# A change to a kernel

A Trainium2 kernel in Tile for eight cores. Each change is traced through the code before it is run; then its result is given, and at the end why.

## The inputs

From the reference program:

~~~python
kernel_name = 'mk_adj_resnorm_d2_adj_r2_4d058d'
~~~

The reference program's inputs, by name, type and shape, before any split over the cores:

~~~text
x: bfloat16 [3327, 256]
adj: bfloat16 [3327, 3327]
L0_gnn_Wks: bfloat16 [8, 256, 64]
L0_gnn_Wqs: bfloat16 [8, 256, 64]
L0_gnn_Wvs: bfloat16 [8, 256, 64]
L0_gnn_Wo: bfloat16 [8, 64, 256]
L1_gnn_W_sa: bfloat16 [256, 256]
L1_gnn_a_sa: bfloat16 [1, 512]
L1_gnn_W_gcnb: bfloat16 [256, 256]
L1_gnn_b_gcnb: bfloat16 [256]
L1_gnn_Wa: bfloat16 [1, 512]
L1_gnn_ba: bfloat16 [1]
L1_gnn_Wb: bfloat16 [1, 512]
L1_gnn_bb: bfloat16 [1]
~~~

## The kernel

This version passes the check below.

~~~python
import concourse.bass as bass
from concourse import mybir
F32 = mybir.dt.float32
BF = mybir.dt.bfloat16
ACTF = mybir.ActivationFunctionType
ALU = mybir.AluOpType
RG = [list(range(8))]
N = 3327
D = 256
Q = 416
NT = 26
EYE = 1.0078125
EB = 22
POOL_MASKS = (3, 7, 11, 15, 19, 23, 98, 101)
LO, HI = 1e-20, 1e30
FE = mybir.ALL_ENGINES
QB = [(0, 128), (128, 128), (256, 128), (384, 32)]
def input_shard_spec():
    return {}
def kernel(tc, ins, outs):
    nc = tc.nc
    x, adj, out = ins["x"], ins["adj"], outs[0]
    Wq, Wk, Wv, Wo = (ins["L0_gnn_W" + s] for s in ("qs", "ks", "vs", "o"))
    pool = tc.sbuf_pool(name="sb", bufs=1)
    psp = tc.psum_pool(name="ps", bufs=1)
    epool = tc.sbuf_pool(name="ep", bufs=1)
    with pool as sb, psp as ps, epool as ep:
        sched = tc.manual_schedule()
        sched.__enter__()
        pid = nc.sync.partition_id()
        pidv = nc.vector.partition_id()
        xq = sb.tile([128, 3, D], BF, name="xq")
        xq3 = sb.tile([32, D], BF, name="xq3")
        wq = sb.tile([128, 2, 8, 64], BF, name="wq")
        wk = sb.tile([128, 2, 8, 64], BF, name="wk")
        wv = sb.tile([128, 2, 8, 64], BF, name="wv")
        wo = sb.tile([128, 4, D + 8], BF, name="wo")
        xl = sb.tile([128, 2, D], BF, name="xl")
        arow = [(sb, ep)[k // 2].tile([104, 3328], BF, tag=("z", "u")[k // 2], bufs=2, name=f"arow{k}") for k in range(4)]
        arow3 = sb.tile([32, 3328], BF, tag="t3", name="arowl")
        blk = sb.tile([128, 3, 128], BF, name="blk")
        last = (pid * 2911 + 6) // 7 + 415
        def load_w(eng, w, src, h0, h1):
            for c in range(2):
                eng.dma_start(out=w[:, c, h0:h1], in_=src[h0:h1, c * 128:(c + 1) * 128, :].rearrange("h p k -> p h k"))
        for k in range(4):
            nc.vector.memset(arow[k][:, N:3328], 0.0)
        nc.vector.memset(arow3[:, N:3328], 0.0)
        load_w(nc.scalar, wk, Wk, 0, 2)
        load_w(nc.scalar, wv, Wv, 0, 2)
        nc.sync.dma_start(out=xq[:], in_=x[bass.ds(pid * Q, 384), :].rearrange("(b p) d -> p b d", p=128))
        nc.sync.dma_start(out=xq3[0:31, :], in_=x[bass.ds(pid * Q + 384, 31), :])
        nc.sync.dma_start(out=xq3[31:32, :], in_=x[bass.ds(last, 1), :])
        def load_adj(k):
            n = 103 if k == 3 else 104
            nc.sync.dma_start(out=arow[k][0:n, 0:N], in_=adj[bass.ds(pid * Q + 104 * k, n), :])
        load_adj(0)
        load_adj(1)
        ident = sb.tile([128, 128], BF, name="ident")
        eyec = sb.tile([128, 128], BF, name="eyec")
        ones = sb.tile([128, 128], BF, name="ones")
        identf = sb.tile([128, 128], F32, name="identf")
        epst = sb.tile([128, 1], F32, name="epst")
        s_all = sb.tile([128, 4, 13], F32, name="s_all")
        nc.gpsimd.memset(ident[:], 0.0)
        nc.gpsimd.affine_select(out=ident[:], in_=ident[:], pattern=[[-1, 128]], compare_op=ALU.not_equal, fill=1.0, base=0, channel_multiplier=1)
        load_w(nc.gpsimd, wq, Wq, 0, 2)
        for r in range(8):
            n = 31 if r == 7 else 32
            nc.gpsimd.dma_start(out=xl[(r % 4) * 32:(r % 4) * 32 + n, r // 4, :], in_=x[Q * r + 384:Q * r + 384 + n, :])
        nc.gpsimd.dma_start(out=xl[127:128, 1, :], in_=x[N - 1:N, :])
        nc.vector.memset(ones[:], 1.0)
        nc.vector.memset(epst[:], 1e-5)
        mhalf = sb.tile([128, 1], F32, name="mhalf")
        nc.vector.memset(mhalf[:], -0.5)
        warm = sb.tile([128, 1], BF, name="warm")
        nc.scalar.activation(warm[:], epst[:], ACTF.Exp)
        nc.vector.tensor_scalar_mul(eyec[:], ident[:], EYE)
        nc.vector.tensor_copy(identf[:], ident[:])
        sel = sb.tile([128, 2], F32, name="sel")
        sel4 = sb.tile([128, 1], F32, name="sel4")
        for h in range(2):
            nc.vector.tensor_tensor(out=sel[:, h:h + 1], in0=identf[:, 32 * h:32 * h + 1], in1=identf[:, 64 + 32 * h:65 + 32 * h], op=ALU.add)
        nc.vector.tensor_tensor(out=sel4[:], in0=sel[:, 0:1], in1=sel[:, 1:2], op=ALU.add)
        def spsum(dt=F32, n=512, name="s"):
            return ps.tile([128, 2, n], dt, tag="s", bufs=3, name=name)
        flip = [0]
        def bank(dt=F32, name="bk"):
            flip[0] ^= 1
            return ps.tile([128, 512 if dt == F32 else 1024], dt, tag=("o", "sm")[flip[0]], bufs=1, name=name)
        def cp(eng, dst, src):
            (eng.copy if eng is nc.scalar else eng.tensor_copy)(dst, src)
        wps = bank(name="warmps")
        for i in range(34):
            nc.tensor.matmul(wps[:, 0:128], lhsT=ones[:], rhs=ones[:], start=True, stop=True)
        xqT = sb.tile([128, 2, Q], BF, name="xqT")
        xlT = sb.tile([128, 2, D], BF, name="xlT")
        for c in range(2):
            pt = spsum(BF, 1024)
            for b in range(3):
                nc.tensor.transpose(pt[:, 0, 128 * b:128 * b + 128], xq[:, b, 128 * c:128 * c + 128], ident[:])
            nc.tensor.transpose(pt[:, 0, 384:416], xq3[:, 128 * c:128 * c + 128], ident[0:32, 0:32])
            cp((nc.vector, nc.scalar)[c], xqT[:, c, :], pt[:, 0, 0:Q])
        qTs = sb.tile([128, 4, Q], BF, name="qT")
        qT = [qTs[:, p] for p in range(4)]
        kvs = [sb.tile([128, 768], BF, name=f"kvs{p}") for p in range(4)]
        kvs0 = kvs[0]
        kv = sb.tile([128, 4, 8, 768], BF, name="kv")
        kvg = [kv[:, p] for p in range(4)]
        kl = sb.tile([128, 4, D], BF, name="kl")
        vl = sb.tile([128, 4, D], BF, name="vl")
        def proj(dst, w, p, src, n, eng):
            t = bank()
            for c in range(2):
                nc.tensor.matmul(t[:, 0:n], lhsT=w[:, c, 2 * p:2 * p + 2, :].rearrange("p h k -> p (h k)"), rhs=src[:, c, 0:n], start=(c == 0), stop=(c == 1))
            cp(eng, dst, t[:, 0:n])
        proj(kvs0[:, 0:384], wk, 0, xqT, 384, nc.vector)
        t = bank()
        for b in range(3):
            for c in range(2):
                nc.tensor.matmul(t[:, 128 * b:128 * b + 128], lhsT=xqT[:, c, 128 * b:128 * b + 128], rhs=wv[:, c, 0:2].rearrange("p h k -> p (h k)"), start=(c == 0), stop=(c == 1))
        cp(nc.scalar, kvs0[:, 384:768], t[:, 0:384])
        cc_cm = tc.collective(replica_groups=RG, shared_outs=kvg, sems=5)
        cc = cc_cm.__enter__()
        incs = []
        def bc(i, dst, src, pat="R p f -> S p R f"):
            incs.append((i, cc.remote_dma_broadcast_einops(dst, src, remote_sem=cc.sems[i], repeat=pat), dst))
        bc(0, kvg[0][:, :, 0:384], kvs0[:, 0:384])
        bc(1, kvg[0][:, :, 384:768], kvs0[:, 384:768])
        nc.vector.tensor_copy(arow[2][0:1, 0:1], kvs0[0:1, 767:768])
        load_adj(2)
        load_adj(3)
        nc.sync.dma_start(out=arow[3][103:104, 0:N], in_=adj[bass.ds(last, 1), :])
        for w, src in ((wk, Wk), (wv, Wv), (wq, Wq)):
            load_w(nc.sync, w, src, 2, 8)
        nc.sync.dma_start(out=arow3[0:31, 0:N], in_=adj[bass.ds(pid * Q + 384, 31), :])
        nc.sync.dma_start(out=arow3[31:32, 0:N], in_=adj[bass.ds(last, 1), :])
        for b in range(3):
            nc.sync.dma_start(out=blk[:, b, :], in_=adj[bass.ds(pid * Q + 128 * b, 128), bass.ds(pid * Q + 128 * b, 128)])
        nc.sync.dma_start(out=wo[:, :, 0:D], in_=Wo[:, :, :].flatten().rearrange("(c p o) -> p c o", p=128, o=D))
        wsa = sb.tile([128, 2, D], BF, name="wsa")
        wgb = sb.tile([128, 2, 258], BF, name="wgb")
        asab = sb.tile([128, 2, D], BF, name="asab")
        w8 = sb.tile([128, 2, 8], BF, name="w8")
        w4, w4l = w8[:, :, 0:4], w8[:, :, 4:8]
        brow = sb.tile([1, 258], BF, name="brow")
        nc.sync.dma_start(out=wsa[:], in_=ins["L1_gnn_W_sa"][:, :].rearrange("(c p) o -> p c o", p=128))
        nc.sync.dma_start(out=wgb[:, :, 0:256], in_=ins["L1_gnn_W_gcnb"][:, :].rearrange("(c p) o -> p c o", p=128))
        with nc.allow_non_contiguous_dma(reason="small vectors"):
            for i, w in enumerate(("Wa", "Wb")):
                v = ins["L1_gnn_" + w][0, :].rearrange("(s c p) -> p s c", p=128, c=2)
                nc.sync.dma_start(out=wgb[:, :, 256 + i], in_=v[:, 0, :])
                nc.sync.dma_start(out=w4[:, :, 2 + i], in_=v[:, 1, :])
        nc.sync.dma_start(out=asab[:].rearrange("p a b -> p (a b)"), in_=ins["L1_gnn_a_sa"][0:1, :].to_broadcast([128, 512]))
        nc.sync.dma_start(out=brow[:, 0:256], in_=ins["L1_gnn_b_gcnb"][:].rearrange("(a b) -> a b", a=1))
        nc.sync.dma_start(out=brow[:, 256:257], in_=ins["L1_gnn_ba"][:].rearrange("(a b) -> a b", a=1))
        nc.sync.dma_start(out=brow[:, 257:258], in_=ins["L1_gnn_bb"][:].rearrange("(a b) -> a b", a=1))
        blk3 = sb.tile([32, 128], BF, name="blk3")
        svT = sb.tile([128, 4, 128], BF, name="svT")
        aT = sb.tile([128, NT, Q], BF, name="aT")
        al = sb.tile([104, 4, 2, 128], BF, name="al")
        def eye(k, eng):
            own = arow[k][:, bass.ds(pidv * Q + 104 * k, 104)]
            nc.vector.tensor_tensor(out=own, in0=own, in1=eyec[0:104, 0:104], op=ALU.max)
            eng.tensor_copy(al[:, k].rearrange("p j (r c) -> p (j r) c", c=32), arow[k][:].rearrange("p (r c) -> p r c", c=Q)[:, :, 384:416])
        def transpose_adj(k, engs, gs=(0, 1, 2)):
            for g in gs:
                pt = bank(BF, "pa")
                ts = list(range(9 * g, min(9 * g + 9, NT)))
                for i, t in enumerate(ts):
                    c0 = (t // 3) * Q + (t % 3) * 128
                    src = arow[k][:, c0:c0 + 128] if t < 24 else al[:, k, t - 24, :]
                    nc.tensor.transpose(pt[:, 104 * i:104 * i + 104], src, ident[0:104, 0:104])
                cp(engs[g], aT[:, ts[0]:ts[-1] + 1, 104 * k:104 * k + 104], pt[:, 0:104 * len(ts)].rearrange("p (a b) -> p a b", b=104))
        ats = sb.tile([128, 4, Q], BF, name="at")
        at = [ats[:, p] for p in range(4)]
        def kT(p, t):
            if t < 24:
                return kvg[p][:, t // 3, (t % 3) * 128:(t % 3) * 128 + 128]
            return kl[:, p, (t - 24) * 128:(t - 24) * 128 + 128]
        def vt(p, t):
            if t < 24:
                return kvg[p][:, t // 3, 384 + (t % 3) * 128:512 + (t % 3) * 128]
            return vl[:, p, (t - 24) * 128:(t - 24) * 128 + 128]
        acc = {}
        es = {}
        def qk(p, t):
            s = spsum(name="sc")
            for h in range(2):
                r = slice(64 * h, 64 * h + 64)
                nc.tensor.matmul(s[:, h, 0:Q], lhsT=kT(p, t)[r, :], rhs=qT[p][r, :], start=True, stop=True)
            e = es[p, t] = ep.tile([128, 2, Q], BF, tag="e", bufs=EB, name="e")
            nc.scalar.activation(e[:], s[:, :, 0:Q], ACTF.Exp, scale=0.125)
        def mask(p, t):
            e = es[p, t]
            (nc.gpsimd if p * NT + t in POOL_MASKS else nc.vector).tensor_tensor(out=e[:], in0=e[:], in1=aT[:, t:t + 1, :].to_broadcast([128, 2, Q]), op=ALU.mult)
        def av(p, t):
            if t == 0:
                acc[p] = (ps.tile([128, 512], F32, tag="o", bufs=1, name="o"), ps.tile([128, 512], F32, tag="sm", bufs=1, name="sm"))
            v = vt(p, t)
            for h in range(2):
                r = slice(64 * h, 64 * h + 64)
                nc.tensor.matmul(acc[p][0][r, 0:Q], lhsT=v[:, r], rhs=es[p, t][:, h, :], start=(t == 0), stop=(t == NT - 1))
            if t == NT - 1:
                if p < 3:
                    oS = ep.tile([128, Q], F32, tag="oS", bufs=1, name="oS")
                    nc.vector.tensor_copy(oS[:], acc[p][0][:, 0:Q])
                else:
                    oS = acc[p][0]
                nrm.setdefault(p, {})["o"] = oS
        def sums(p, t):
            for h in range(2):
                g = 32 * h + 64 * (t % 2)
                nc.tensor.matmul(acc[p][1][g:g + 32, 0:Q], lhsT=ones[:, 0:32], rhs=es[p, t][:, h, :], start=(t < 2), stop=(t >= NT - 2), tile_position=(0, g))
            if t == NT - 1:
                smT = ep.tile([128, 13, 32], F32, tag="smS", bufs=1, name="smT")
                nrm.setdefault(p, {})["s"] = smT
                nc.vector.transpose(smT[:].rearrange("p a b -> p (a b)"), acc[p][1][:, 0:Q])
        nrm = {}
        def norm_s(p, other=None):
            smT = nrm[p]["s"]
            for g in (0, 2, 1, 3):
                h = 32 * (g // 2)
                nc.vector.tensor_tensor(out=s_all[32 * g:32 * g + 32, p, :], in0=smT[h:h + 32, :, 0], in1=smT[64 + h:96 + h, :, 0], op=ALU.add)
            rr = ep.tile([128, 13], F32, tag="rr", bufs=2, name="rr")
            nc.vector.reciprocal(rr[:], s_all[:, p, :])
            if other is not None:
                other()
            rp = ep.tile([128, 512], F32, tag="rp", bufs=1, name="rp")
            nrm[p]["r"] = rp
            nc.vector.transpose(rp[:, 0:Q].rearrange("p (a b) -> p a b", b=32), rr[:].unsqueeze(2).to_broadcast([128, 13, 32]))
        def norm(p):
            norm_s(p)
            nc.vector.tensor_tensor(out=at[p], in0=nrm[p]["o"][:], in1=nrm[p]["r"][:, 0:Q], op=ALU.mult)
        eye(0, nc.gpsimd)
        transpose_adj(0, (nc.scalar, nc.vector, nc.scalar))
        proj(qT[0], wq, 0, xqT, Q, nc.vector)
        eye(1, nc.gpsimd)
        transpose_adj(1, (nc.vector, nc.scalar, nc.vector))
        for i, inc, dst in incs:
            cc.wait_inc(cc.sems[i], inc, acquire=[dst])
        def xl_t():
            pt = bank(BF)
            for c in range(2):
                for j in range(2):
                    nc.tensor.transpose(pt[:, 256 * c + 128 * j:256 * c + 128 * j + 128], xl[:, j, 128 * c:128 * c + 128], ident[:])
            nc.vector.tensor_copy(xlT[:].rearrange("p a b -> p (a b)"), pt[:, 0:512])
        def mm(out, lhsT, rhs):
            for c in range(2):
                nc.tensor.matmul(out, lhsT=lhsT(c), rhs=rhs(c), start=(c == 0), stop=(c == 1))
        def w2(w, p):
            return lambda c: w[:, c, 2 * p:2 * p + 2, :].rearrange("p h k -> p (h k)")
        def kv_proj(p):
            t = spsum()
            mm(t[:, 0, 0:384], w2(wk, p), lambda c: xqT[:, c, 0:384])
            for b in range(3):
                mm(t[:, 1, 128 * b:128 * b + 128], lambda c: xqT[:, c, 128 * b:128 * b + 128], w2(wv, p))
            nc.vector.tensor_copy(kvs[p][:].rearrange("p (a b) -> p a b", b=384), t[:, :, 0:384])
        def ql_proj(p):
            t = spsum()
            if p:
                mm(t[:, 0, 0:Q], w2(wq, p), lambda c: xqT[:, c, :])
            mm(t[:, 1, 0:256], w2(wk, p), lambda c: xlT[:, c, :])
            for j in range(2):
                mm(t[:, 1, 256 + 128 * j:384 + 128 * j], lambda c: xlT[:, c, 128 * j:128 * j + 128], w2(wv, p))
            if p:
                nc.vector.tensor_copy(qT[p], t[:, 0, 0:Q])
            nc.vector.tensor_copy(kl[:, p, :], t[:, 1, 0:256])
            nc.vector.tensor_copy(vl[:, p, :], t[:, 1, 256:512])
        def eye_t(k, g):
            if g == 0:
                eye(k, nc.gpsimd)
            transpose_adj(k, (nc.vector,) * 3, (g,))
        def send(p):
            bc(p + 1, kvg[p], kvs[p][:])
            i, inc, dst = incs[-1]
            cc.wait_inc(cc.sems[i], inc, acquire=[dst])
        tiles = [(p, t) for p in range(4) for t in range(NT)]
        fill = {0: [xl_t], 2: [lambda: ql_proj(0)],
                7: [lambda: eye_t(2, 0)], 8: [lambda: eye_t(2, 1)], 9: [lambda: eye_t(2, 2)],
                10: [lambda: eye_t(3, 0), lambda: masks(3)], 11: [lambda: eye_t(3, 1), lambda: masks(6)], 12: [lambda: eye_t(3, 2), lambda: masks(9)],
                13: [lambda: masks(12)], 16: [lambda: kv_proj(1), lambda: send(1)]}
        sfill = {3: [lambda: ql_proj(1)], 4: [lambda: kv_proj(2), lambda: send(2)], 5: [lambda: ql_proj(2), lambda: small()], 6: [lambda: (lambda: norm(0))],
                 8: [lambda: kv_proj(3), lambda: send(3), lambda: cc_cm.__exit__(None, None, None)], 9: [lambda: ql_proj(3)], 11: [lambda: (lambda: norm(1))], 12: [lambda: ex.update(woT=small_w())],
                 13: [lambda: small_t(), lambda: small_x(ex["woT"])], 15: [lambda: (lambda: norm(2))]}
        srg = sb.tile([128, 8, 3], F32, name="srg")
        srd = nc.dram_tensor("srd", [256, 1], F32)
        x1d = nc.dram_tensor("x1d", [256, D], BF)
        ex = {}
        def open_x1():
            ex["x1g"] = [ep.tile([128, 8, D], BF, tag="u", bufs=2, name=f"x1g{b}") for b in range(2)] + [sb.tile([128, 8, D], BF, tag="t3", name="x1g2")]
            ex["cm"] = tc.collective(replica_groups=RG, shared_outs=[srg[:], *(g[:] for g in ex["x1g"]), srd[:, :], x1d[:, :]], sems=6)
            ex["cc"] = ex["cm"].__enter__()
        def bcx(i, dst, src, pat="R p f -> S p R f"):
            c = ex["cc"]
            inc = c.remote_dma_broadcast_einops(dst, src, remote_sem=c.sems[i], repeat=pat)
            c.wait_inc(c.sems[i], inc, acquire=[dst])
        masked = [0]
        def masks(hi):
            for i in range(masked[0], min(hi, len(tiles))):
                mask(*tiles[i])
            masked[0] = hi
        wlr = sb.tile([128, 2, 2], F32, name="wlr")
        junk = sb.tile([128, D], F32, name="junk")
        wlf = sb.tile([128, 2, 2], F32, name="wlf")
        wsum = sb.tile([128, 4], F32, name="wsum")
        wof = sb.tile([128, 4, 4], F32, name="wof")
        def small():
            a3 = arow3[:].rearrange("p (r c) -> p r c", c=Q)
            nc.vector.tensor_copy(blk3[:].rearrange("p (r c) -> p r c", c=32), a3[:, bass.ds(pidv // 4 * 4, 4), 384:416])
            g = nc.gpsimd
            for c in range(2):
                for i in range(2):
                    g.tensor_tensor(out=junk[:], in0=wsa[:, c, :], in1=asab[:, i, :], op=ALU.mult)
                    n = D
                    while n > 1:
                        n //= 2
                        o = junk[:, 0:n] if n > 1 else wlr[:, c, i:i + 1]
                        g.tensor_tensor(out=o, in0=junk[:, 0:n], in1=junk[:, n:2 * n], op=ALU.add)
            g.tensor_copy(w4[:, :, 0:2], wlr[:])
            g.memset(w4l, 0.0)
            g.tensor_tensor(out=wlf[:], in0=wlr[:], in1=w4[:, :, 0:2], op=ALU.subtract)
            g.tensor_copy(w4l[:, :, 0:2], wlf[:])
        def small_w():
            pt = spsum(BF, 1024, "pw")
            for c in range(2):
                for p in range(4):
                    nc.tensor.transpose(pt[:, 0, 512 * c + 128 * p:512 * c + 128 * p + 128], wo[:, p, 128 * c:128 * c + 128], ident[:])
            woT = ep.tile([128, 8, 128], BF, tag="rp", bufs=1, name="woT")
            nc.vector.tensor_copy(woT[:].rearrange("p a b -> p (a b)"), pt[:, 0, :])
            return woT
        def small_x(woT):
            t = spsum(name="wx")
            for p in range(5):
                k = 0
                for c in range(2):
                    for w in (w4, w4l):
                        nc.tensor.matmul(t[:, 0, 4 * p:4 * p + 4], lhsT=(woT[:, 4 * c + p, :] if p < 4 else ones[:]), rhs=w[:, c, :], start=(k == 0), stop=(k == 3))
                        k += 1
            nc.vector.tensor_copy(wof[:].rearrange("p a b -> p (a b)"), t[:, 0, 0:16])
            nc.vector.tensor_copy(wsum[:], t[:, 0, 16:20])
            nc.vector.tensor_copy(wo[:, :, D:D + 4], wof[:])
            nc.vector.tensor_tensor(out=wof[:], in0=wof[:], in1=wo[:, :, D:D + 4], op=ALU.subtract)
            nc.vector.tensor_copy(wo[:, :, D + 4:D + 8], wof[:])
        def small_t():
            pt = spsum(BF, 1024, "pa")
            for b in range(3):
                nc.tensor.transpose(pt[:, 0, 128 * b:128 * b + 128], blk[:, b, :], ident[:])
            nc.tensor.transpose(pt[:, 0, 384:416], blk3[:], ident[0:32, 0:32])
            nc.vector.tensor_copy(svT[:].rearrange("p a b -> p (a b)")[:, 0:Q], pt[:, 0, 0:Q])
        counts = [0, 0, 6, 6, 6, 8, 6, 6, 6, 4, 4, 6, 6, 6, 8, 8, 8]
        nxt = 0
        for j, n in enumerate(counts):
            group = tiles[nxt:nxt + n]
            nxt += n
            def scores(lo, hi):
                for i in range(lo, min(hi, len(tiles))):
                    qk(*tiles[i])
                    for f in fill.get(i, ()):
                        f()
            scores(6 * j, 6 * j + 3)
            k = 6 if j > 2 else 4
            for a in group[0:k]:
                av(*a)
            scores(6 * j + 3, 6 * j + 5)
            for a in group[k:]:
                av(*a)
            later = [f() for f in sfill.get(j, ())]
            scores(6 * j + 5, 6 * j + 6)
            for a in group:
                sums(*a)
            if j >= 2:
                masks(6 * j + 6)
            for f in later:
                if callable(f):
                    f()
            if j == 14:
                open_x1()
        def yp(b):
            return (ya, yb)[b // 2][0:QB[b][1], b % 2, 0:D]
        def y_mm(y, b, first, ps_):
            q0, n = QB[b]
            y = y[0:n, b % 2, 0:D + 8]
            for p in ps_:
                nc.tensor.matmul(y, lhsT=at[p][:, q0:q0 + n], rhs=wo[:, p, :], start=(p == 0), stop=(p == 3))
                if p == 0:
                    nc.tensor.matmul(y[:, 0:D], lhsT=ident[0:n, 0:n], rhs=(xq[:, b, :] if b < 3 else xq3[:]), start=False, stop=False)
                    for c in range(2):
                        nc.tensor.matmul(y[:, D:D + 8], lhsT=xqT[:, c, q0:q0 + n], rhs=w8[:, c, :], start=False, stop=False)
        ok = sb.tile([128, 53], F32, name="ok")
        okb = sb.tile([128, 1], BF, name="okb")
        bad = sb.tile([1, 1], mybir.dt.int32, name="bad")
        sv = s_all[:].rearrange("p a b -> p (a b)")
        def check_lo(lo, hi):
            nc.vector.tensor_scalar(out=ok[:, lo:hi], in0=sv[:, lo:hi], scalar1=LO, scalar2=None, op0=ALU.is_ge)
        def check_hi(lo, hi):
            nc.vector.scalar_tensor_tensor(out=ok[:, lo:hi], in0=sv[:, lo:hi], scalar=HI, in1=ok[:, lo:hi], op0=ALU.is_le, op1=ALU.mult)
        qk(3, 24)
        qk(3, 25)
        for i in range(94, 98):
            av(*tiles[i])
        masks(len(tiles))
        check_lo(0, 39)
        check_hi(0, 39)
        nc.vector.tensor_reduce(out=ok[:, 52:53], in_=ok[:, 0:39], op=ALU.min, axis=mybir.AxisListType.X)
        for i in (98, 99):
            av(*tiles[i])
        for i in range(94, 100):
            sums(*tiles[i])
        for i in range(100, 104):
            sums(*tiles[i])
        for i in range(100, 104):
            av(*tiles[i])
        ya = spsum(name="ya")
        y_mm(ya, 0, True, range(3))
        mv = [sb.tile([128, 4, 2], F32, name=f"mv{i}") for i in range(2)]
        for m in mv:
            nc.vector.memset(m[:], 1.0)
        rs = [sb.tile([128, 4], F32, name=f"rs{i}") for i in range(2)]
        nm = [sb.tile([128, 4], F32, name="nm")]
        x1f = sb.tile([128, 4, D], F32, tag="z", bufs=2, name="x1f")
        x1b = sb.tile([128, 4, D], BF, name="x1b")
        x1l = sb.tile([128, 2, D], BF, name="x1l")
        srl = sb.tile([128, 2], F32, name="srl")
        sx = sb.tile([128, 4, 4], F32, name="sx")
        tx = ep.tile([128, 4, 4], F32, tag="st2", bufs=1, name="tx")
        lr = ep.tile([128, 4, 128], F32, tag="rp2", bufs=1, name="lr")
        x1g = ex["x1g"]
        def ln_apply(k, d, z, b, n, eng):
            if eng is nc.scalar:
                nc.scalar.activation(d, z, ACTF.Identity, scale=rs[k][0:n, b:b + 1], bias=nm[k][0:n, b:b + 1])
            else:
                eng.tensor_scalar(out=d, in0=z, scalar1=mv[k][0:n, b, 0:1], scalar2=rs[k][0:n, b:b + 1], op0=ALU.subtract, op1=ALU.mult)
        nc.scalar.activation(warm[:], epst[:], ACTF.Sqrt)
        st = ps.tile([128, 512], F32, tag="sm", bufs=1, name="st")
        QF = (0, 128, 256, 288)
        fp = spsum(name="fp")
        yb = spsum(name="yb")
        norm_s(3, lambda: check_lo(39, 52))
        check_hi(39, 52)
        def at3(b):
            q0, n = QB[b]
            nc.vector.tensor_tensor(out=at[3][:, q0:q0 + n], in0=acc[3][0][:, q0:q0 + n], in1=nrm[3]["r"][:, q0:q0 + n], op=ALU.mult)
        def stats0(bs, other=None):
            sts = {b: ep.tile([128, 6], F32, tag="st", bufs=4, name="st") for b in bs}
            for b in bs:
                nc.vector.bn_stats(sts[b][0:QB[b][1], :], yp(b))
            if other is not None:
                other()
            for b in bs:
                n = QB[b][1]
                nc.vector.bn_aggr(mv[0][0:n, b, :], sts[b][0:n, :])
        def rstd0():
            r = rs[0][:]
            nc.scalar.activation(r, mv[0][:, :, 1], ACTF.Sqrt, bias=epst[:])
            mu = mv[0][:, :, 0].unsqueeze(1).to_broadcast([128, 4, 4])
            nc.vector.tensor_tensor(out=tx[:], in0=wsum[:].unsqueeze(2).to_broadcast([128, 4, 4]), in1=mu, op=ALU.mult)
            columns(0, ALU.subtract)
            nc.vector.reciprocal(r, r)
            nc.vector.scalar_tensor_tensor(out=nm[0][:], in0=mv[0][:, :, 0], scalar=-1.0, in1=r, op0=ALU.mult, op1=ALU.mult)
        def columns(k, op):
            lo = D + k
            nc.vector.tensor_tensor(out=tx[:, :, 0:2], in0=ya[:, :, lo:lo + 4].rearrange("p b i -> p i b"), in1=tx[:, :, 0:2], op=op)
            nc.vector.tensor_tensor(out=tx[:, :, 2], in0=yb[:, 0, lo:lo + 4], in1=tx[:, :, 2], op=op)
            nc.vector.tensor_tensor(out=tx[0:32, :, 3], in0=yb[0:32, 1, lo:lo + 4], in1=tx[0:32, :, 3], op=op)
        def fallback():
            top = sb.tile([128, 2, Q], F32, tag="t2", name="top")[:]
            fb = sb.tile([128, 2, 2, Q], F32, tag="z", bufs=2, name="fb")
            sm, mb = fb[:, 0], fb[:, 1]
            bias = ep.tile([128, 1, Q], F32, tag="e", bufs=EB, name="bias")
            e = ep.tile([128, 2, Q], BF, tag="e", bufs=EB, name="fe")
            mx = ep.tile([128, 4], F32, tag="rr", bufs=2, name="mx")
            mxr = ep.tile([128, 4, 128], F32, tag="rp", bufs=1, name="mxr")
            tp, o, den = yb, acc[3][0], st
            qc = ep.tile([128, 1, Q], BF, tag="e", bufs=EB, name="qc")
            kc = ep.tile([128, 2, 128], BF, tag="e", bufs=EB, name="kc")
            def masked_scores(p, t):
                if isinstance(t, tuple):
                    r, b = t
                    src = kv[:, bass.ds(p, 1), bass.ds(r, 1), :].rearrange("p a r (c n) -> p (a r c) n", c=2)
                    nc.scalar.copy(kc[:], src[:, :, 128 * b:128 * b + 128])
                    a = aT[:, bass.ds(r * 3 + b, 1), :]
                else:
                    for i, w in enumerate((kl, vl)):
                        nc.scalar.copy(kc[:, i:i + 1, :], w[:, bass.ds(p, 1), 128 * (t - 24):128 * (t - 24) + 128])
                    a = aT[:, t:t + 1, :]
                for h in range(2):
                    r = slice(64 * h, 64 * h + 64)
                    nc.tensor.matmul(ya[:, h, 0:Q], lhsT=kc[r, 0, :], rhs=qc[r, 0, :], start=True, stop=True)
                nc.vector.tensor_scalar(out=bias[:], in0=a, scalar1=-1.0, scalar2=10.24, op0=ALU.add, op1=ALU.mult)
                nc.vector.scalar_tensor_tensor(out=bias[:], in0=bias[:], scalar=1e30, in1=bias[:], op0=ALU.mult, op1=ALU.min)
                nc.vector.tensor_tensor(out=sm, in0=ya[:, :, 0:Q], in1=bias[:].to_broadcast([128, 2, Q]), op=ALU.add)
            def largest(p, t):
                masked_scores(p, t)
                nc.vector.tensor_tensor(out=top, in0=top, in1=sm, op=ALU.max)
            def attend(p, t, first=False, last_=False):
                masked_scores(p, t)
                nc.vector.tensor_tensor(out=sm, in0=sm, in1=mb, op=ALU.subtract)
                nc.scalar.activation(e[:], sm, ACTF.Exp, scale=0.125)
                for h in range(2):
                    r = slice(64 * h, 64 * h + 64)
                    nc.tensor.matmul(o[r, 0:Q], lhsT=kc[:, 1, r], rhs=e[:, h, :], start=first, stop=last_)
                for h in range(2):
                    r = slice(64 * h, 64 * h + 64)
                    nc.tensor.matmul(den[r, 0:Q], lhsT=ones[:, 0:64], rhs=e[:, h, :], start=first, stop=last_)
            with tc.For_i(0, 4) as p:
                nc.vector.memset(top, -3e38)
                nc.vector.tensor_copy(qc[:], qTs[:, bass.ds(p, 1), :])
                with tc.For_i(0, 8) as r:
                    for b in range(3):
                        largest(p, (r, b))
                largest(p, 24)
                largest(p, 25)
                for h in range(2):
                    for b, q0 in enumerate(QF):
                        nc.tensor.transpose(tp[:, 0, 128 * b:128 * b + 128], top[:, h, q0:q0 + 128], identf[:])
                    nc.vector.tensor_reduce(out=mx[:], in_=tp[:, 0, :].rearrange("p (a b) -> p a b", b=128), op=ALU.max, axis=mybir.AxisListType.X)
                    nc.vector.tensor_copy(mxr[:], mx[:].unsqueeze(2).to_broadcast([128, 4, 128]))
                    for b, q0 in enumerate(QF):
                        nc.tensor.transpose(tp[:, 1, q0:q0 + 128], mxr[:, b, :], identf[:])
                    nc.vector.tensor_copy(mb[:, h, :], tp[:, 1, 0:Q])
                attend(p, 24, first=True)
                with tc.For_i(0, 8) as r:
                    for b in range(3):
                        attend(p, (r, b))
                attend(p, 25, last_=True)
                nc.vector.reciprocal(top[:, 0, :], den[:, 0:Q])
                nc.vector.tensor_tensor(out=ats[:, bass.ds(p, 1), :], in0=o[:, 0:Q].unsqueeze(1), in1=top[:, 0:1, :], op=ALU.mult)
            for b in range(4):
                y_mm((ya, yb)[b // 2], b, True, range(4))
        at3(0)
        nc.vector.tensor_reduce(out=okb[:], in_=ok[:, 39:53], op=ALU.min, axis=mybir.AxisListType.X)
        for b in range(1, 4):
            at3(b)
        y_mm(ya, 1, True, range(3))
        y_mm(yb, 2, True, range(3))
        y_mm(ya, 0, False, (3,))
        nc.tensor.matmul(fp[0:1, 0, 0:1], lhsT=okb[:], rhs=ones[:, 0:1], start=True, stop=True)
        y_mm(ya, 1, False, (3,))
        y_mm(yb, 3, True, range(3))
        y_mm(yb, 2, False, (3,))
        y_mm(yb, 3, False, (3,))
        stats0((0, 1), lambda: nc.vector.tensor_scalar(out=bad[:], in0=fp[0:1, 0, 0:1], scalar1=127.5, scalar2=None, op0=ALU.is_lt))
        stats0((2, 3))
        rstd0()
        def keep_warm(k):
            for i in range(k):
                nc.tensor.matmul(acc[3][0][:, 0:Q], lhsT=ones[:], rhs=xqT[:, 0, :], start=True, stop=True)
        keep_warm(5)
        flag = nc.values_load(bad[0:1, 0:1], engines=FE, skip_runtime_bounds_check_because="a comparison gives 0 or 1")
        with tc.If(flag != 0, preferred_fallthrough_block=False):
            fallback()
            stats0(range(4))
            rstd0()
        def apply0(b, eng):
            n = QB[b][1]
            ln_apply(0, x1b[0:n, b, :], yp(b), b, n, eng)
        slp = ps.tile([128, 512], F32, tag="sm", bufs=1, name="slp")
        keep_warm(7)
        apply0(0, nc.scalar)
        nc.scalar.activation(warm[:], epst[:], ACTF.Exp)
        columns(4, ALU.add)
        nc.vector.tensor_tensor(out=sx[:], in0=tx[:], in1=rs[0][:].unsqueeze(1).to_broadcast([128, 4, 4]), op=ALU.mult)
        nc.vector.tensor_copy(lr[:], sx[:, 0, :].unsqueeze(2).to_broadcast([128, 4, 128]))
        apply0(1, nc.vector)
        bcx(2, x1g[0][:], x1b[:, 0, :])
        bcx(0, srg[:], sx[:, 1, 0:3])
        bcx(1, srd[:, :], sx[0:32, 1, 3:4], "R p f -> S (R p) f")
        bcx(3, x1g[1][:], x1b[:, 1, :])
        apply0(2, nc.scalar)
        for b in range(3):
            nc.vector.tensor_copy(aT[:, bass.ds(pidv * 3 + b, 1), 128 * b:128 * b + 128], svT[:, b:b + 1, :])
        nc.vector.tensor_copy(aT[:, bass.ds(pidv // 4 + 24, 1), 384:416], svT[:, 3:4, 0:32])
        apply0(3, nc.vector)
        bcx(4, x1g[2][:], x1b[:, 2, :])
        bcx(5, x1d[:, :], x1b[0:32, 3, :], "R p f -> S (R p) f")
        ex["cm"].__exit__(None, None, None)
        nc.sync.dma_start(out=srl[:], in_=srd[:, :].rearrange("(j p) f -> p (j f)", p=128))
        nc.sync.dma_start(out=x1l[:], in_=x1d[:, :].rearrange("(j p) f -> p j f", p=128))
        for b, (q0, n) in enumerate(QB):
            nc.tensor.transpose(slp[:, q0:q0 + n], lr[0:n, b, :], identf[0:n, 0:n])
        keep_warm(5)
        def x1t(t):
            return x1g[t % 3][:, t // 3, :] if t < 24 else x1l[:, t - 24, :]
        order = [3 * r + b for b in range(3) for r in range(8)] + [24, 25]
        cl = sb.tile([128, 1, Q], BF, name="cl")
        nc.scalar.activation(cl[:, 0, :], slp[:, 0:Q], ACTF.Exp, scale=-0.01)
        def x1_res(b):
            n = QB[b][1]
            ln_apply(0, x1f[0:n, b, :], yp(b), b, n, nc.scalar)
        es = {}
        ets = []
        for g in range(NT // 2):
            a, b = order[2 * g:2 * g + 2]
            et = ep.tile([128, 2, Q], BF, tag="e", bufs=EB, name="et")
            es[a], es[b] = et[:, 0, :], et[:, 1, :]
            ets.append(et)
        POOL_E = (3, 5, 6, 8, 9, 11, 12)
        e1s = [ep.tile([128, 2, Q], BF, tag="e", bufs=EB, name="e1") for k in range(5)]
        def pre(g, eng):
            a, b = order[2 * g:2 * g + 2]
            eng.tensor_tensor(out=ets[g][:], in0=aT[:, a:b + 1:b - a, :], in1=cl[:].to_broadcast([128, 2, Q]), op=ALU.mult)
        for g in POOL_E:
            pre(g, nc.gpsimd)
        for g in range(3):
            pre(g, nc.vector)
        nsr = sb.tile([128, 26], F32, name="nsr")
        dsr = sb.tile([128, 26], F32, name="dsr")
        aA = spsum(name="aA")
        for i, t in enumerate(order):
            for c in range(2):
                nc.tensor.matmul(aA[:, c, 0:Q], lhsT=x1t(t)[:, 128 * c:128 * c + 128], rhs=aT[:, t, :], start=(i == 0), stop=(i == NT - 1))
        gA = sb.tile([128, 2, Q], BF, name="gA")
        gE = sb.tile([128, 2, Q], BF, name="gE")
        sES = sb.tile([128, Q], F32, name="sES")
        rden = sb.tile([128, 4], F32, name="rden")
        gate = sb.tile([128, 2, 4], F32, name="gate")
        nc.vector.memset(gate[:], 0.0)
        t2 = sb.tile([128, 4, D], F32, tag="t2", name="t2")
        z2 = sb.tile([128, 4, D], F32, tag="z", bufs=2, name="z2")
        ob = sb.tile([128, 4, D], BF, name="ob")
        PARTS = [(0, 256), (256, 160)]
        aE = {}
        sE = {}
        fb = {}
        fa = {}
        def att(part, lo, hi, sums_):
            q0, n = PARTS[part]
            for i in range(lo, hi):
                t = order[i]
                for c in range(2):
                    nc.tensor.matmul(aE[part][:, c, 0:n], lhsT=x1t(t)[:, 128 * c:128 * c + 128], rhs=es[t][:, q0:q0 + n], start=(i == 0), stop=(i == NT - 1))
            for k in range(*sums_):
                q = 32 * (k % 4)
                nc.tensor.matmul(sE[part][q:q + 32, 0:n], lhsT=ones[:, 0:32], rhs=es[order[k]][:, q0:q0 + n], start=(k < 4), stop=(k >= NT - 4), tile_position=(0, q))
        def open_part(part):
            aE[part] = spsum(name="aE")
            sE[part] = ps.tile([128, 512], F32, tag=("o", "sm")[part], bufs=1, name="sE")
        def conv(b):
            q0, n = QB[b]
            f = fb[b // 2][0:n, b % 2, 0:D + 2]
            for c in range(2):
                nc.tensor.matmul(f, lhsT=gA[:, c, q0:q0 + n], rhs=wgb[:, c, :], start=(c == 0), stop=False)
            nc.tensor.matmul(f, lhsT=ones[0:1, 0:n], rhs=brow[:], start=False, stop=True)
        def gates(part):
            lo = 2 * part
            for b in (lo, lo + 1):
                n = QB[b][1]
                nc.vector.tensor_tensor(out=gate[0:n, :, b], in0=fb[part][0:n, b % 2, D:D + 2], in1=sx[0:n, 2:4, b], op=ALU.add)
            g = gate[:, :, lo:lo + 2]
            nc.scalar.activation(g, g, ACTF.Tanh, scale=0.5)
            nc.vector.tensor_scalar(out=g, in0=g, scalar1=0.5, scalar2=0.5, op0=ALU.mult, op1=ALU.add)
        def gated(b):
            n = QB[b][1]
            nc.scalar.activation(t2[0:n, b, :], fb[b // 2][0:n, b % 2, 0:D], ACTF.Copy, scale=gate[0:n, 1, b:b + 1])
        def prep_den(part):
            q0, n = PARTS[part]
            nc.vector.tensor_scalar_add(sES[:, q0:q0 + n], sE[part][:, 0:n], 2.5e-6)
        def prep(part):
            q0, n = PARTS[part]
            nc.scalar.copy(gE[:, 0, q0:q0 + n], aE[part][:, 0, 0:n])
            nc.scalar.copy(gE[:, 1, q0:q0 + n], aE[part][:, 1, 0:n])
        def mix(b):
            q0, n = QB[b]
            f = fa[b]
            for c in range(2):
                nc.tensor.matmul(f[0:n, 0:D], lhsT=gE[:, c, q0:q0 + n], rhs=wsa[:, c, :], start=(c == 0), stop=(c == 1))
        def den(b):
            q0, n = QB[b]
            d = sE[b // 2][0:n, 300 + b:301 + b]
            nc.tensor.matmul(d, lhsT=sES[:, q0:q0 + n], rhs=sel4[:], start=True, stop=True)
        def out_r(b):
            n = QB[b][1]
            r = rden[0:n, b:b + 1]
            nc.vector.reciprocal(r, sE[b // 2][0:n, 300 + b:301 + b])
            nc.vector.tensor_tensor(out=r, in0=r, in1=gate[0:n, 0, b:b + 1], op=ALU.mult)
        def out_a(b):
            n = QB[b][1]
            z = z2[0:n, b, :]
            nc.vector.scalar_tensor_tensor(out=z, in0=fa[b][0:n, 0:D], scalar=rden[0:n, b:b + 1], in1=t2[0:n, b, :], op0=ALU.mult, op1=ALU.add)
            nc.scalar.activation(z, z, ACTF.Tanh, scale=0.5)
        def out_z(b):
            n = QB[b][1]
            z = z2[0:n, b, :]
            nc.vector.scalar_tensor_tensor(out=z, in0=z, scalar=0.5, in1=x1f[0:n, b, :], op0=ALU.mult, op1=ALU.add)
        sts = {}
        def out_s(b):
            n = QB[b][1]
            st = sts[b] = ep.tile([128, 6], F32, tag="st", bufs=4, name="st")
            nc.vector.bn_stats(st[0:n, :], z2[0:n, b, :])
        def out_b(b):
            n = QB[b][1]
            nc.vector.bn_aggr(mv[1][0:n, b, :], sts[b][0:n, :])
            r = rs[1][0:n, b:b + 1]
            nc.vector.tensor_scalar_add(r, mv[1][0:n, b, 1:2], 1e-5)
            nc.gpsimd.tensor_tensor(out=r, in0=r, in1=mhalf[0:n, :], op=ALU.pow)
        def out_c(b):
            n = QB[b][1]
            ln_apply(1, ob[0:n, b, :], z2[0:n, b, :], b, n, nc.vector)
            if b == 2:
                send_out(4, og[0:64, :, 2, :], ob[0:64, 2, :])
                send_out(2, og[64:128, :, 2, :], ob[64:128, 2, :])
            elif b == 3:
                send_out(3, od[:, :], ob[0:32, 3, :], "R p f -> S (R p) f")
            else:
                send_out(b, og[:, :, b, :], ob[:, b, :])
        og = kv[:, 1].rearrange("p r (b d) -> p r b d", b=3)
        od = nc.dram_tensor("od", [256, D], BF)
        def send_out(i, dst, src, pat="R p f -> S p R f"):
            inc = occ.remote_dma_broadcast_einops(dst, src, remote_sem=occ.sems[i], repeat=pat)
            occ.wait_inc(occ.sems[i], inc, acquire=[dst])
        def store(b):
            if b < 3:
                for lo, hi in ([(0, 128)] if b < 2 else [(0, 64), (64, 128)]):
                    v = out[128 * b + lo:128 * b + hi, :]
                    nc.sync.dma_start(out=bass.AP(v.tensor, v.offset, [[D, hi - lo], [Q * D, 8], [1, D]]), in_=og[lo:hi, :, b, :])
            else:
                nc.scalar.dma_start(out=out[0:7 * Q, :].rearrange("(r q) d -> r q d", q=Q)[:, 384:416, :], in_=od[0:224, :].rearrange("(r q) d -> r q d", q=32))
                nc.scalar.dma_start(out=out[7 * Q + 384:N, :], in_=od[224:255, :])
        nc.scalar.activation(nsr[:, 0:24], srg[:].rearrange("p r b -> p (r b)"), ACTF.Copy, scale=-1.0)
        nc.scalar.activation(dsr[:, 0:24], srg[:].rearrange("p r b -> p (r b)"), ACTF.Exp, scale=-0.01)
        with tc.collective(replica_groups=RG, shared_outs=[og, od[:, :]], sems=5) as occ:
            for i, t in enumerate(order):
                if i == 22:
                    nc.scalar.activation(nsr[:, 24:26], srl[:], ACTF.Copy, scale=-1.0)
                    nc.scalar.activation(dsr[:, 24:26], srl[:], ACTF.Exp, scale=-0.01)
                    nc.scalar.copy(gA[:, 0, :], aA[:, 0, 0:Q])
                    nc.scalar.copy(gA[:, 1, :], aA[:, 1, 0:Q])
                e1t = e1s[i // 2 % 5]
                nc.scalar.activation(e1t[:, i % 2, :], slp[:, 0:Q], ACTF.Exp, bias=nsr[:, t:t + 1], scale=-1.0)
                nc.vector.tensor_scalar(out=es[t], in0=es[t], scalar1=dsr[:, t:t + 1], scalar2=None, op0=ALU.mult)
                if i % 2 == 1:
                    g = i // 2 + 3
                    if g < NT // 2 and g not in POOL_E:
                        pre(g, nc.vector)
                    nc.vector.tensor_tensor(out=ets[i // 2][:], in0=ets[i // 2][:], in1=e1t[:], op=ALU.min)
                if 9 <= i < 13:
                    x1_res(i - 9)
            open_part(0)
            att(0, 0, 13, (0, 12))
            att(0, 13, NT, (12, NT))
            fb[0] = spsum(name="fb")
            conv(0)
            prep_den(0)
            prep(0)
            conv(1)
            gates(0)
            gated(0)
            gated(1)
            open_part(1)
            t = spsum(name="fa")
            fa[0], fa[1] = t[:, 0], t[:, 1]
            den(0)
            mix(0)
            den(1)
            mix(1)
            out_r(0)
            out_a(0)
            out_r(1)
            out_a(1)
            fb[1] = spsum(name="fb")
            conv(2)
            conv(3)
            gates(1)
            gated(2)
            gated(3)
            out_z(0)
            out_s(0)
            out_z(1)
            out_b(0)
            out_s(1)
            out_c(0)
            out_b(1)
            out_c(1)
            att(1, 0, 13, (0, 12))
            store(0)
            store(1)
            att(1, 13, 19, (12, NT))
            prep_den(1)
            att(1, 19, 25, (0, 0))
            den(2)
            den(3)
            att(1, 25, NT, (0, 0))
            prep(1)
            fa[2] = spsum(name="fa")[:, 0]
            fa[3] = ps.tile([128, 512], F32, tag="o", bufs=1, name="fa")
            mix(2)
            mix(3)
            out_r(2)
            out_r(3)
            out_a(2)
            out_a(3)
            out_z(2)
            out_s(2)
            out_b(2)
            out_z(3)
            out_s(3)
            out_c(2)
            out_b(3)
            out_c(3)
            store(2)
            store(3)
        sched.__exit__(None, None, None)
~~~

## The check

Each version is built for the chip and then run in the instruction-level simulator with its race detector on. The run must end, and the outputs must be finite and agree with the reference within bounds. A version can fail by a data race, a semaphore race, a deadlock, NaN or inf, wrong values, a read of memory that it has not written, or a refusal by the build. The simulator fills memory that was never written with NaN and refuses most reads of bytes that still belong to an earlier tile. Tile gives a tile its slot at its first write; tiles of one tag take their slots in the order in which the code first writes them, while other ready work may be reordered; a deadlock over slots is found when the kernel is built.

## Change 1, to the kernel above

~~~diff
--- before.py
+++ after.py
@@ -168,8 +168,8 @@
                 pt = bank(BF, "pa")
                 ts = list(range(9 * g, min(9 * g + 9, NT)))
                 for i, t in enumerate(ts):
-                    c0 = (t // 3) * Q + (t % 3) * 128
-                    src = arow[k][:, c0:c0 + 128] if t < 24 else al[:, k, t - 24, :]
+                    c0 = ((t - 2) // 3) * Q + ((t - 2) % 3) * 128
+                    src = arow[k][:, c0:c0 + 128] if t > 1 else al[:, k, t, :]
                     nc.tensor.transpose(pt[:, 104 * i:104 * i + 104], src, ident[0:104, 0:104])
                 cp(engs[g], aT[:, ts[0]:ts[-1] + 1, 104 * k:104 * k + 104], pt[:, 0:104 * len(ts)].rearrange("p (a b) -> p a b", b=104))
         ats = sb.tile([128, 4, Q], BF, name="at")
@@ -182,8 +182,12 @@
             if t < 24:
                 return kvg[p][:, t // 3, 384 + (t % 3) * 128:512 + (t % 3) * 128]
             return vl[:, p, (t - 24) * 128:(t - 24) * 128 + 128]
+        place = {(p, t): (t + 2) % NT if p == 0 else t for p in range(4) for t in range(NT)}
+        tiles = sorted(place, key=lambda a: (a[0], place[a]))
         acc = {}
         es = {}
+        def row(t):
+            return (t + 2) % NT
         def qk(p, t):
             s = spsum(name="sc")
             for h in range(2):
@@ -193,15 +197,16 @@
             nc.scalar.activation(e[:], s[:, :, 0:Q], ACTF.Exp, scale=0.125)
         def mask(p, t):
             e = es[p, t]
-            (nc.gpsimd if p * NT + t in POOL_MASKS else nc.vector).tensor_tensor(out=e[:], in0=e[:], in1=aT[:, t:t + 1, :].to_broadcast([128, 2, Q]), op=ALU.mult)
+            (nc.gpsimd if p * NT + place[p, t] in POOL_MASKS else nc.vector).tensor_tensor(out=e[:], in0=e[:], in1=aT[:, row(t):row(t) + 1, :].to_broadcast([128, 2, Q]), op=ALU.mult)
         def av(p, t):
-            if t == 0:
+            k = place[p, t]
+            if k == 0:
                 acc[p] = (ps.tile([128, 512], F32, tag="o", bufs=1, name="o"), ps.tile([128, 512], F32, tag="sm", bufs=1, name="sm"))
             v = vt(p, t)
             for h in range(2):
                 r = slice(64 * h, 64 * h + 64)
-                nc.tensor.matmul(acc[p][0][r, 0:Q], lhsT=v[:, r], rhs=es[p, t][:, h, :], start=(t == 0), stop=(t == NT - 1))
-            if t == NT - 1:
+                nc.tensor.matmul(acc[p][0][r, 0:Q], lhsT=v[:, r], rhs=es[p, t][:, h, :], start=(k == 0), stop=(k == NT - 1))
+            if k == NT - 1:
                 if p < 3:
                     oS = ep.tile([128, Q], F32, tag="oS", bufs=1, name="oS")
                     nc.vector.tensor_copy(oS[:], acc[p][0][:, 0:Q])
@@ -209,10 +214,11 @@
                     oS = acc[p][0]
                 nrm.setdefault(p, {})["o"] = oS
         def sums(p, t):
+            k = place[p, t]
             for h in range(2):
-                g = 32 * h + 64 * (t % 2)
-                nc.tensor.matmul(acc[p][1][g:g + 32, 0:Q], lhsT=ones[:, 0:32], rhs=es[p, t][:, h, :], start=(t < 2), stop=(t >= NT - 2), tile_position=(0, g))
-            if t == NT - 1:
+                g = 32 * h + 64 * (k % 2)
+                nc.tensor.matmul(acc[p][1][g:g + 32, 0:Q], lhsT=ones[:, 0:32], rhs=es[p, t][:, h, :], start=(k < 2), stop=(k >= NT - 2), tile_position=(0, g))
+            if k == NT - 1:
                 smT = ep.tile([128, 13, 32], F32, tag="smS", bufs=1, name="smT")
                 nrm.setdefault(p, {})["s"] = smT
                 nc.vector.transpose(smT[:].rearrange("p a b -> p (a b)"), acc[p][1][:, 0:Q])
@@ -232,13 +238,6 @@
         def norm(p):
             norm_s(p)
             nc.vector.tensor_tensor(out=at[p], in0=nrm[p]["o"][:], in1=nrm[p]["r"][:, 0:Q], op=ALU.mult)
-        eye(0, nc.gpsimd)
-        transpose_adj(0, (nc.scalar, nc.vector, nc.scalar))
-        proj(qT[0], wq, 0, xqT, Q, nc.vector)
-        eye(1, nc.gpsimd)
-        transpose_adj(1, (nc.vector, nc.scalar, nc.vector))
-        for i, inc, dst in incs:
-            cc.wait_inc(cc.sems[i], inc, acquire=[dst])
         def xl_t():
             pt = bank(BF)
             for c in range(2):
@@ -267,6 +266,17 @@
                 nc.vector.tensor_copy(qT[p], t[:, 0, 0:Q])
             nc.vector.tensor_copy(kl[:, p, :], t[:, 1, 0:256])
             nc.vector.tensor_copy(vl[:, p, :], t[:, 1, 256:512])
+        eye(0, nc.gpsimd)
+        transpose_adj(0, (nc.scalar, nc.vector, nc.scalar))
+        proj(qT[0], wq, 0, xqT, Q, nc.vector)
+        xl_t()
+        ql_proj(0)
+        qk(0, 24)
+        qk(0, 25)
+        eye(1, nc.gpsimd)
+        transpose_adj(1, (nc.vector, nc.scalar, nc.vector))
+        for i, inc, dst in incs:
+            cc.wait_inc(cc.sems[i], inc, acquire=[dst])
         def eye_t(k, g):
             if g == 0:
                 eye(k, nc.gpsimd)
@@ -275,9 +285,7 @@
             bc(p + 1, kvg[p], kvs[p][:])
             i, inc, dst = incs[-1]
             cc.wait_inc(cc.sems[i], inc, acquire=[dst])
-        tiles = [(p, t) for p in range(4) for t in range(NT)]
-        fill = {0: [xl_t], 2: [lambda: ql_proj(0)],
-                7: [lambda: eye_t(2, 0)], 8: [lambda: eye_t(2, 1)], 9: [lambda: eye_t(2, 2)],
+        fill = {7: [lambda: eye_t(2, 0)], 8: [lambda: eye_t(2, 1)], 9: [lambda: eye_t(2, 2)],
                 10: [lambda: eye_t(3, 0), lambda: masks(3)], 11: [lambda: eye_t(3, 1), lambda: masks(6)], 12: [lambda: eye_t(3, 2), lambda: masks(9)],
                 13: [lambda: masks(12)], 16: [lambda: kv_proj(1), lambda: send(1)]}
         sfill = {3: [lambda: ql_proj(1)], 4: [lambda: kv_proj(2), lambda: send(2)], 5: [lambda: ql_proj(2), lambda: small()], 6: [lambda: (lambda: norm(0))],
@@ -355,7 +363,8 @@
             nxt += n
             def scores(lo, hi):
                 for i in range(lo, min(hi, len(tiles))):
-                    qk(*tiles[i])
+                    if i > 1:
+                        qk(*tiles[i])
                     for f in fill.get(i, ()):
                         f()
             scores(6 * j, 6 * j + 3)
@@ -479,11 +488,11 @@
                     r, b = t
                     src = kv[:, bass.ds(p, 1), bass.ds(r, 1), :].rearrange("p a r (c n) -> p (a r c) n", c=2)
                     nc.scalar.copy(kc[:], src[:, :, 128 * b:128 * b + 128])
-                    a = aT[:, bass.ds(r * 3 + b, 1), :]
+                    a = aT[:, bass.ds(r * 3 + (b + 2), 1), :]
                 else:
                     for i, w in enumerate((kl, vl)):
                         nc.scalar.copy(kc[:, i:i + 1, :], w[:, bass.ds(p, 1), 128 * (t - 24):128 * (t - 24) + 128])
-                    a = aT[:, t:t + 1, :]
+                    a = aT[:, row(t):row(t) + 1, :]
                 for h in range(2):
                     r = slice(64 * h, 64 * h + 64)
                     nc.tensor.matmul(ya[:, h, 0:Q], lhsT=kc[r, 0, :], rhs=qc[r, 0, :], start=True, stop=True)
@@ -569,8 +578,8 @@
         bcx(3, x1g[1][:], x1b[:, 1, :])
         apply0(2, nc.scalar)
         for b in range(3):
-            nc.vector.tensor_copy(aT[:, bass.ds(pidv * 3 + b, 1), 128 * b:128 * b + 128], svT[:, b:b + 1, :])
-        nc.vector.tensor_copy(aT[:, bass.ds(pidv // 4 + 24, 1), 384:416], svT[:, 3:4, 0:32])
+            nc.vector.tensor_copy(aT[:, bass.ds(pidv * 3 + (b + 2), 1), 128 * b:128 * b + 128], svT[:, b:b + 1, :])
+        nc.vector.tensor_copy(aT[:, bass.ds(pidv // 4, 1), 384:416], svT[:, 3:4, 0:32])
         apply0(3, nc.vector)
         bcx(4, x1g[2][:], x1b[:, 2, :])
         bcx(5, x1d[:, :], x1b[0:32, 3, :], "R p f -> S (R p) f")
@@ -599,7 +608,7 @@
         e1s = [ep.tile([128, 2, Q], BF, tag="e", bufs=EB, name="e1") for k in range(5)]
         def pre(g, eng):
             a, b = order[2 * g:2 * g + 2]
-            eng.tensor_tensor(out=ets[g][:], in0=aT[:, a:b + 1:b - a, :], in1=cl[:].to_broadcast([128, 2, Q]), op=ALU.mult)
+            eng.tensor_tensor(out=ets[g][:], in0=aT[:, row(a):row(b) + 1:b - a, :], in1=cl[:].to_broadcast([128, 2, Q]), op=ALU.mult)
         for g in POOL_E:
             pre(g, nc.gpsimd)
         for g in range(3):
@@ -609,7 +618,7 @@
         aA = spsum(name="aA")
         for i, t in enumerate(order):
             for c in range(2):
-                nc.tensor.matmul(aA[:, c, 0:Q], lhsT=x1t(t)[:, 128 * c:128 * c + 128], rhs=aT[:, t, :], start=(i == 0), stop=(i == NT - 1))
+                nc.tensor.matmul(aA[:, c, 0:Q], lhsT=x1t(t)[:, 128 * c:128 * c + 128], rhs=aT[:, row(t), :], start=(i == 0), stop=(i == NT - 1))
         gA = sb.tile([128, 2, Q], BF, name="gA")
         gE = sb.tile([128, 2, Q], BF, name="gE")
         sES = sb.tile([128, Q], F32, name="sES")
~~~

### Trace

1. The hunks, in order.
 - `transpose_adj`: the source for aT row t becomes column block t-2 of `arow[k]` for t > 1, and `al[:, k, t, :]` for t = 0, 1. Touches aT [128,26,416], `al`, and PSUM tags "o"/"sm".
 - New `place`, `tiles` and `row(t) = (t+2) % 26`.
 - `mask`: pool choice by `place`, aT index by `row`.
 - `av` and `sums`: start/stop, accumulator opening and column group by `k = place[p, t]`.
 - The block eye(0) ... wait_inc moves below `ql_proj`. `xl_t()`, `ql_proj(0)`, `qk(0,24)` and `qk(0,25)` are inserted before eye(1). Tags "o"/"sm", "s" and "e" are used earlier.
 - `tiles` and fill entries 0 and 2 are removed; `scores` skips qk for i = 0, 1.
 - Fallback: aT indices +2, or `row(t)`.
 - svT copies: aT rows `pidv*3 + (b+2)` and `pidv // 4`.
 - `pre` and the aA matmul use `row`.

2. aT layout. t=0: `al[:, k, 0, :]`, the old tile 24. t=1: the old tile 25. t=2: c0 = 0, old tile 0. t=13: index 11, c0 = 3*416 + 2*128 = 1504, old tile 11. t=25: index 23, c0 = 7*416 + 256 = 3168, ending at 3296, inside 3328. `row`: 24→0, 25→1, 0→2, 11→13, 23→25. Map and layout agree. Group sizes stay 9, 9, 8, and 9*104 = 936 fits the 1024 BF columns of a bank.

3. Does group 0 now read `al` before it is written? `eye(k, ...)` writes all of `al[:, k]` with `eng.tensor_copy(al[:, k]...)`, and it is called before `transpose_adj(k)` for k = 0, 1. For k = 2, 3, `eye_t` runs it when `g == 0`, ahead of that same group's transposes. The copy is on gpsimd from SBUF to SBUF, and Tile puts the semaphore between it and the PE read. PE waits slightly earlier for it, nothing more. The diagonal `max` on `own` also precedes the copy. Closed.

4. The order of tiles. For p = 0, place 0 is t=24, place 1 is t=25, place 2 is t=0, and place 25 is t=23. For p > 0 place is t. `sorted` over the dict keys gives 104 pairs: (0,24),(0,25),(0,0)...(0,23),(1,0)...(3,25). `tiles[94:104]` is still p=3, t=16..25, so the explicit `qk(3,24)`, `qk(3,25)` in the tail are still tiles[102] and [103]. The counts loop scores i = 0..101. Each tile has exactly one qk: i = 0, 1 by the hoisted calls, i = 2..101 by the loop, and two in the tail.

5. Accumulation flags for p = 0. `av(0,24)` has k = 0, so it allocates acc[0] and has start=True; `av(0,23)` has k = 25, stop=True and the oS copy. The two heads write partitions 0-63 and 64-127, which are different quadrants, so their has_written clears do not meet (PSUM page of the Trainium skill: the zero region is bank × written quadrants). `sums`: k=0 gives g = 0, 32; k=1 gives g = 64, 96; k < 2 starts each of the four quadrants once. k=24, 25 (t=22, 23) stop them, and smT is read after k=25, the last issued. Had the parity come from t it would be the same, since 24 and 0 are both even. Does acc[p] exist when `sums` runs? Within a group every `av` precedes every `sums`. Closed.

6. Masks. `masks(3)` at i = 10, after `eye_t(3,0)`, takes places 0..2. Their aT rows are row(24)=0, row(25)=1, row(0)=2, all in group 0 (rows 0..8). `masks(9)` ends at row 8 and `masks(12)` needs rows 9..11, group 1, filled at i = 11. By i = 12 all three groups for all k are written. For p=1, t=0 reads row 2 and t=25 reads row 1. With `p * NT + place` the pool masks fall at the same positions 3, 7, ..., 101, and `es` is present since qk ran for places 0 and 1. Clean.

7. The hoisted calls: who writes their inputs? `xl_t` reads `xl`, loaded by the gpsimd DMAs near the top, including row 127 of half 1; `ident` is written before. `xlT` is written by the vector copy inside `xl_t`. `ql_proj(0)` skips `wq`, and reads `wk`, `wv` heads 0 and 1, loaded by `load_w(nc.scalar, wk, Wk, 0, 2)` and its `wv` partner. It writes `kl[:, 0]` and `vl[:, 0]`. `qk(0,24)` takes `kT` from `kl[:, 0, 0:128]` and `qT[0]`, written by the preceding `proj`. Neither call touches `kvg[0]`, so running before `cc.wait_inc` reads no remote bytes. The first reader of kvg[0] is `qk(0,0)` at i = 2, after the waits. The names `mm`, `w2`, `xl_t`, `ql_proj` are all defined above the moved block, and the `qk` and `row` definitions lie higher still. Nothing undefined.

8. Slots. "s" has three: the two xq transposes, then ql_proj's `t`, then two `sc` tiles reusing the first two slots, whose readers (the xqT copies) were issued long before. The next is `qk(0,0)`, which reuses ql_proj's slot after the vector copies. "o"/"sm": flip alternates; transpose_adj(0) takes three, proj one, xl_t one, transpose_adj(1) three, each evacuated by a scalar or vector copy issued right after. acc[0] takes both tags only at j=2, after `scores(12, 15)`, so after `eye_t(3,2)`. "e": first writes are the Exps of places 0, 1, 2, ..., the same order as their masks and frees; 22 slots, and the first av is at j=2 after i=14, or 15 tiles. No slot wait closes a cycle.

9. Could the earlier PE work deadlock across cores? Both broadcasts are issued before the moved block. PE now waits on `xl`, whose DMAs are in the gpsimd queue ahead of eye(0)'s copy and depend on nothing remote. Vector runs xlT, kl, vl copies before eye(1), which waits for `load_adj(1)`, issued early. `load_adj(2)` waits on the small vector copy into arow[2], issued before all of this. The `cc.wait_inc` loop keeps its place after transpose_adj(1), with the same semaphores and increments. Closed.

10. All other aT users. svT: own tile 3*pid+b goes to row 3*pid+b+2, maximum 21+4 = 25. The tail tile 24 + pid//4 goes to row pid//4, 0 or 1. This matches `row`. `pre`: (0,3) gives 2:6:3, rows 2 and 5; (20,23) gives 22:26:3, rows 22 and 25; the last pair (24,25) gives 0:2:1, rows 0 and 1. Does the wrap ever split a pair? The b=2 run has eight entries, so pairs end at (20,23), and (24,25) wraps whole. aA uses `row(t)` beside `x1t(t)`. es tiles and nsr/dsr keep the t index on both sides.

11. Fallback: `r * 3 + (b + 2)` runs 2..25 while kc comes from kv tile 3r+b; `row(24)` = 0, `row(25)` = 1 beside kl/vl tiles 0 and 1. Its start at `attend(p, 24, first=True)` is unchanged. Every aT reader and writer is now in the rotated layout.

12. Weighing. No new memory and no new semaphore. A summation order for p = 0 changes only fp32 rounding. No fault was found. The riskiest new access is `qk(0,24)` before the collective's wait; it closes on `return kl[:, p, ...]` fed by `ql_proj(0)` just above. The second is the missed-index risk in aT, closed by steps 2, 6, 10 and 11. The forecast is a pass, with a small remainder for how the builder treats the manual schedule around the open collective.

Verdict before the run: it passes the check (chance of passing: 93 in 100).

### Result

The version passed the check.

## Why change 1 passed

A near version read memory that it had not written, or went out of bounds:

~~~text
concourse.bass_interp.WorkerFailure: Worker process crashed during simulation: 1 (exit code 1), 2 (exit code 1), 3 (exit code 1), 4 (exit code 1), 5 (exit code 1), 6 (exit code 1), 7 (exit code 1), 8 (exit code 1)
Worker 1 raised RuntimeError: Attempt to read data for sbuf tensor aT_277 (id: 46) accessed memory that's partially uninitialized
(The other workers' errors are in this exception's `raised`, and on stderr.)
~~~

From that version to this one (the hunks that bear on the fault; 4 others are left out):

~~~diff
--- before.py
+++ after.py
@@ -169,6 +169,6 @@
                 ts = list(range(9 * g, min(9 * g + 9, NT)))
                 for i, t in enumerate(ts):
-                    c0 = (t // 3) * Q + (t % 3) * 128
-                    src = arow[k][:, c0:c0 + 128] if t < 24 else al[:, k, t - 24, :]
+                    c0 = ((t - 2) // 3) * Q + ((t - 2) % 3) * 128
+                    src = arow[k][:, c0:c0 + 128] if t > 1 else al[:, k, t, :]
                     nc.tensor.transpose(pt[:, 104 * i:104 * i + 104], src, ident[0:104, 0:104])
                 cp(engs[g], aT[:, ts[0]:ts[-1] + 1, 104 * k:104 * k + 104], pt[:, 0:104 * len(ts)].rearrange("p (a b) -> p a b", b=104))
@@ -187,4 +187,6 @@
         acc = {}
         es = {}
+        def row(t):
+            return (t + 2) % NT
         def qk(p, t):
             s = spsum(name="sc")
@@ -196,5 +198,5 @@
         def mask(p, t):
             e = es[p, t]
-            (nc.gpsimd if p * NT + place[p, t] in POOL_MASKS else nc.vector).tensor_tensor(out=e[:], in0=e[:], in1=aT[:, t:t + 1, :].to_broadcast([128, 2, Q]), op=ALU.mult)
+            (nc.gpsimd if p * NT + place[p, t] in POOL_MASKS else nc.vector).tensor_tensor(out=e[:], in0=e[:], in1=aT[:, row(t):row(t) + 1, :].to_broadcast([128, 2, Q]), op=ALU.mult)
         def av(p, t):
             k = place[p, t]
~~~

The change moves tiles 24 and 25 to the first two places of p = 0, so they are masked first. The easiest break is timing inside aT: `masks(3)` runs at i = 10, straight after `eye_t(3, 0)`, when only group 0 (rows 0 to 8) of the k = 3 columns 312 to 415 has been transposed. The passing code keeps this right because `src = arow[k][:, c0:c0 + 128] if t > 1 else al[:, k, t, :]` puts old tiles 24 and 25 into rows 0 and 1, and `mask` reads `aT[:, row(t):row(t) + 1, :]`, giving rows 0, 1, 2 for places 0 to 2.

The near version kept tiles 24 and 25 in rows 24 and 25, in group 2 (rows 18 to 25). Group 2 of k = 3 is first written by `eye_t(3, 2)` at i = 12, after `masks(3)` and `masks(6)`. Its mask therefore read columns nobody had written, which fits the message naming `aT_277` as "partially uninitialized"; that the mask of place 0 is the reader is likely, since no instruction is named.

The rule comes from the check: a read of unwritten memory can fail a version, and dependency tracking cannot order a read after a write issued later. The other uses (`pre`, the aA matmul, the svT copies, the fallback) apply the same rotation.

On a chip. No chip run of this version is shown, and a pass in the simulator leaves that open.

The trace in hindsight. The forecast was right. Step 6 decided it: places 0 to 2 read rows 0 to 2, all in group 0, before groups 1 and 2 of k = 3 exist; step 2 supplies the layout. The slot count of step 8 holds when recounted: `counts` begins 0, 0, 6, so j = 0 and 1 score i = 0 to 11, and `scores(12, 15)` brings the total to 15 tiles before the first `av`, which fits in 22 slots. The run settles the doubt left in step 12 about the schedule around the open collective. The fallback indices of step 11 lie in a conditional arm; whether the run took it is not shown.

To carry over. When a change reorders the tiles that consume a buffer filled in groups, compare each early reader's row with the groups already written at that point, and check that every other user of the buffer follows the same renumbering.
